# A change to a kernel

A Trainium2 kernel in raw Bass for eight cores. Each change is traced through the code before it is run; then its result is given, and at the end why.

## The inputs

From the reference program:

~~~python
kernel_name = 'mk_seq_postln_d1_jaxref_2048_d365c6'
~~~

The reference program's inputs, by name, type and shape, before any split over the cores:

~~~text
L0_attn_u: float32 [4, 4096, 2048]
L0_attn_A_factors: float32 [8, 2, 2]
L0_attn_W_b_rank: float32 [2048, 64]
L0_attn_W_b_state: float32 [64, 256]
L0_attn_W_c_rank: float32 [256, 64]
L0_attn_W_c_model: float32 [64, 2048]
L0_attn_D_vec: float32 [2048]
L0_ffn_gate_w: float32 [8192, 2048]
L0_ffn_gate_b: float32 [8192]
L0_ffn_val_w: float32 [8192, 2048]
L0_ffn_val_b: float32 [8192]
L0_ffn_out_w: float32 [2048, 8192]
L0_ffn_out_b: float32 [2048]
~~~

## The kernel

This version passes the check below. Parts that the changes do not touch are left out, as marked.

~~~python
import contextlib
import numpy as np
import ml_dtypes
import concourse.bass as bass
import concourse.mybir as mybir
# ... lines 6 to 11 stand in the diff
AF = mybir.ActivationFunctionType
ALU = mybir.AluOpType
AX = mybir.AxisListType
NCORE = 8
TOK = 2048
DM = 2048
HID = 8192
NT = 16
NK = 16
NH = 64
NJ = 2 * NH
NA = 28
NVA = 25
NG = 4
UT = 256
NU = TOK // UT
NAB = 4
INV_D = 1.0 / DM
INV_W = 1.0 / (DM * HID)
EPS = 1e-5
# ... lines 32 to 41 stand in the diff
JOBS = [(G_, i) for i in range(NA)]
for _k in range(NA):
    JOBS += [(G_, NA + _k), (V_, NA + _k), (V_, _k)]
for _i in range(2 * NA, NH):
    JOBS += [(G_, _i), (V_, _i)]
VORDER = [i for m, i in JOBS if m == V_]
VAL_AT = [[] for _ in range(NJ)]
for _q in range(NH):
    VAL_AT[_q * NVA // NH].append(_q)
OWS = NA
OWQ = OWS + 50
OW_AT = [[] for _ in range(NJ + 1)]
# ... lines 54 to 59 stand in the diff
C_SH = 64
C_T = 80
NCOL = 112
def build_program(debug=False):
    nc = bass.Bass("TRN2", target_bir_lowering=False,
                   dynamic_dma_scratch_size=4096)
    def dram_in(name, shape, dt=F32):
        return nc.dram_tensor(name, shape, dt, kind="ExternalInput").ap()
    ut_h = dram_in("ut", [NU, 2, 128, 8 * UT])
    gw_h = dram_in("gw", [NH, 128, DM])
    vw_h = dram_in("vw", [NH, 128, DM])
    ow_h = dram_in("ow", [NH, 128, DM])
    gb_h = dram_in("gb", [128, NH])
    vb_h = dram_in("vb", [128, NH])
    ob_h = dram_in("ob", [128, DM])
    dv_h = dram_in("dv", [128, NK])
    wbr_h = dram_in("wbr", [128, 1024])
    wbs_h = dram_in("wbs", [64, 256])
    wcr_h = dram_in("wcr", [128, 128])
    wcm_h = dram_in("wcm", [64, DM])
    a_h = dram_in("afac", [64, 32])
    idf_h = dram_in("idf", [128, 128])
    idb_h = dram_in("idb", [128, 128], BF16)
    out_h = nc.dram_tensor("out", [TOK, DM], F32, kind="ExternalOutput").ap()
    scr_kind = "ExternalOutput" if debug else "Internal"
# ... lines 85 to 91 stand in the diff
        return ctx.enter_context(nc.sbuf_tensor(name, shape, dt))
    cols = keep("cols", [128, NCOL])
    idf = keep("idf_s", [128, 128])
    idb = keep("idb_s", [128, 128], BF16)
    ones = keep("ones", [128, 128])
    acc_w = [keep("acc_g", [128, NH]), keep("acc_v", [128, NH])]
    acc_o = keep("acc_o", [128, NH])
    gbc = keep("gbc", [128, NH])
    vbc = keep("vbc", [128, NH])
    a_bc = keep("a_bc", [64, 32])
    rs = keep("rs", [128, 2])
    zs = keep("zs", [128, 16])
    junk = keep("junk", [128, 2048], BF16)
    wst = [keep("wst%d" % i, [128, DM]) for i in range(NWS)]
    os_ = [keep("os%d" % i, [128, DM]) for i in range(2)]
    park = keep("park", [128, TOK])
    habs = keep("habs", [128, TOK])
# ... lines 109 to 117 left out
    xq = [first("xq%d" % i, [128, DM], BF16) for i in range(2)]
    obb = first("obb", [128, DM])
    dgm = first("dgm", [128, NK, 128])
    wcm = first("wcm_s", [64, DM])
    wbr = first("wbr_s", [128, 1024])
    gbx = [first("gbx%d" % i, [128, 128]) for i in range(2)]
    t1b = [first("t1b%d" % i, [64, UT]) for i in range(2)]
    t2b = [first("t2b%d" % i, [64, UT]) for i in range(2)]
    gmat = first("gmat", [64, 64])
    dvc = first("dvc", [128, NK])
    ph1.close()
    ub = os_
    x1b = [park, habs]
    ph2 = contextlib.ExitStack()
# ... lines 132 to 138 stand in the diff
    ph2.close()
# ... lines 140 to 153 stand in the diff
    wbs = x1b[0][0:64, 0:256]
    bf0 = x1b[0][0:64, 256:512]
    bf1 = x1b[0][0:64, 512:768]
    bft = x1b[0][0:64, 768:1024]
    btT = x1b[0][:, 1024:1152]
    wcr = x1b[0][:, 1152:1280]
    pA = ctx.enter_context(nc.psum_tensor("pA", [128, 2048], F32))
    pB = ctx.enter_context(nc.psum_tensor("pB", [128, 2048], F32))
    pset = [pA, pB]
# ... lines 163 to 167 left out
    def sem(name):
        return ctx.enter_context(nc.semaphore(name))
# ... lines 170 to 179 left out
    d_ow = sems("d_ow", NOW)
    d_hs = sems("d_hs", NHS)
    d_x1 = sems("d_x1", NZ)
    d_ob = sem("d_ob")
    st_x1 = sems("st_x1", 2)
    st_h = sems("st_h", 2)
    st_oq = sems("st_oq", 2)
    st_out = sems("st_out", NZ)
# ... lines 188 to 199 left out
    v_thg = sem("v_thg")
    v_totv = sem("v_totv")
    v_thv = sem("v_thv")
    v_wq = sem("v_wq")
    v_ev = sem("v_ev")
    v_h = sem("v_h")
    v_lasth = sem("v_lasth")
    v_lastmax = sem("v_lastmax")
    v_max = sem("v_max")
# ... lines 209 to 214 stand in the diff
    v_hs = sem("v_hs")
    v_z = sem("v_z")
    v_mean = sem("v_mean")
    v_out = sem("v_out")
    a_z = sem("a_z")
    a_rs = sem("a_rs")
    a_abs = sem("a_abs")
    a_vabs = sem("a_vabs")
    a_wq = sem("a_wq")
# ... lines 224 to 228 left out
    a_hq = sem("a_hq")
    a_zs = sem("a_zs")
# ... lines 231 to 237 left out
    p_totg = sem("p_totg")
    p_totv = sem("p_totv")
    p_job = sem("p_job")
    p_lastq = sem("p_lastq")
    p_toto = sem("p_toto")
    p_mt = sem("p_mt")
    p_shrow = sem("p_shrow")
    p_ch = sem("p_ch")
    def col(i, n=1):
# ... lines 247 to 252 stand in the diff
    def sp(e):
        e.dma_start(a_bc[:, :], a_h[:, :]).then_inc(d_setup, 16)
        e.dma_start(wbs, wbs_h[:, :]).then_inc(d_setup, 16)
        e.dma_start(wcr, wcr_h[:, :]).then_inc(d_setup, 16)
        e.dma_start(idf[:, :], idf_h[:, :]).then_inc(d_setup, 16)
        e.dma_start(dvc[:, :], dv_h[:, :]).then_inc(d_setup, 16)
        e.dma_start(wbr[:, :], wbr_h[:, :]).then_inc(d_wbr, 16)
        e.dma_start(wcm[:, :], wcm_h[:, :]).then_inc(d_setup, 16)
        e.dma_start(idb[:, :], idb_h[:, :]).then_inc(d_setup, 16)
# ... lines 262 to 270 left out
        def store_x1(s):
            e.wait_ge(g_x1, s + 1)
            e.dma_start(x1_scr[s, :, :], x1b[s % 2][:, :]
                        ).then_inc(st_x1[s % 2], 16)
        def load_pa(j):
            if j >= NWS:
                e.wait_ge(a_abs, j - NWS + 1)
            e.dma_start(wst[j % NWS][:, :], gw_h[(j + NWS) % NH, :, :]
# ... lines 279 to 282 left out
        for s in range(NT):
# ... lines 284 to 288 left out
                store_x1(s - 1)
        store_x1(NT - 1)
        def load_w(j):
            e.wait_ge(v_wq, j - NWS + 1)
            e.dma_start(wst[j % NWS][:, :], w_src(j)
                        ).then_inc(d_w[j % NWS], 16)
        def load_os(n):
            if n >= 2:
                if n - 2 < NH:
# ... lines 298 to 310 stand in the diff
            e.dma_start(h_scr[VORDER[v], :, :], hb[v % 2][:, :]
                        ).then_inc(st_h[v % 2], 16)
        def load_vs(q):
            if q >= 4:
                e.wait_ge(a_vabs, q - 3)
            e.dma_start(vst[q % 4][:, :], vw_h[q, :, :]
                        ).then_inc(d_vs[q % 4], 16)
        def store_sg(i):
            e.wait_ge(a_silu, i + 1)
            e.dma_start(sg_scr[i, :, :], sg[i % 2][:, :]
                        ).then_inc(st_sg[i % 2], 16)
        def load_sg(k):
            if k == 0:
                e.wait_ge(st_sg[0], 16 * (NA // 2))
                e.wait_ge(st_sg[1], 16 * (NA // 2))
# ... lines 326 to 365 stand in the diff
        for i in range(2):
            e.wait_ge(st_x1[i], 16 * (NT // 2))
        for q in VAL_AT[0]:
            load_vs(q)
        for j in range(NWS, 7):
            load_w(j)
        oq_due, v_due = 0, 0
        for j in range(NJ):
            for n in OW_AT[j - 1] if j else ():
# ... lines 375 to 381 left out
                v_due += 1
            if j + 7 < NJ:
                load_w(j + 7)
            for q in VAL_AT[j + 1] if j + 1 < NJ else ():
                load_vs(q)
            if j == OWS - 2:
                e.wait_ge(a_vabs, NH)
            for n in OW_AT[j + 1]:
                load_os(n)
# ... lines 391 to 435 stand in the diff
        def turn(s):
            e.wait_ge(v_xq, s + 1)
            if s >= 1:
                e.wait_ge(v_srow, s)
            if s % 2 == 1:
                e.wait_ge(v_t2, min((s + 1) // 2 + 2, NU))
            for k in range(NK):
                e.transpose(p_tr[:, k * 128:(k + 1) * 128],
                                 xq[s % 2][:, k * 128:(k + 1) * 128],
# ... lines 445 to 447 left out
        def rank(b):
            if b >= 1:
                e.wait_ge(v_t2, b)
            for kt in range(NK):
                i = b % 2 * 2 + kt // 8
                if kt % 8 == 0:
                    e.wait_ge(d_ut[i], 16 * (b // 2 + 1))
                mm = e.matmul(p_t1[0:64, 0:UT],
                              wbr[:, kt * 64:(kt + 1) * 64],
                              utb[i][:, kt % 8, :],
                              start=(kt == 0), stop=(kt == NK - 1))
            mm.then_inc(p_t1s, 1)
# ... lines 460 to 465 left out
        def model(s):
            b, t = s // 2, s % 2
            tok = slice(t * 128, (t + 1) * 128)
# ... lines 469 to 474 left out
            for c in range(4):
# ... lines 476 to 478 left out
                for k in range(4 * c, 4 * c + 4):
                    mm = e.matmul(p_y_[:, k * 128:(k + 1) * 128],
# ... lines 481 to 483 left out
            mm.then_inc(p_y, 1)
# ... lines 485 to 509 left out
        turn(NT - 2)
        turn(NT - 1)
        e.wait_ge(v_totg, 1)
        e.matmul(p_t2[:, 0:1], ones[:, :], col(C_TOTG), start=True,
                 stop=True).then_inc(p_totg, 1)
        def turn_max(s0, s1, dst):
            for s in range(s0, s1):
                mm = e.transpose(dst[:, (s - s0) * 128:(s - s0 + 1) * 128],
                                 hmax[:, s * 128:(s + 1) * 128], idf[:, :])
            mm.then_inc(p_mt, 1)
        def turn_spread(s0, s1, dst):
            for s in range(s0, s1):
                mm = e.transpose(dst[:, (s - s0) * 128:(s - s0 + 1) * 128],
                                 spread[:, s * 128:(s + 1) * 128], idf[:, :])
            mm.then_inc(p_shrow, 1)
        for j in range(NJ):
            ps = pset[j % 2]
            e.wait_ge(v_wq, j + 1)
            if j == NVA:
                e.wait_ge(v_totv, 1)
                e.wait_ge(v_ev, j - 1)
                e.matmul(ps[:, 0:1], ones[:, :], col(C_TOTV), start=True,
                         stop=True).then_inc(p_totv, 1)
                e.wait_ge(v_thv, 1)
            elif j == OWQ:
                e.wait_ge(v_toto, 1)
                e.wait_ge(v_ev, j - 1)
                e.matmul(ps[:, 0:1], ones[:, :], col(C_TOTO), start=True,
# ... lines 538 to 541 left out
            elif j == 0:
                e.wait_ge(a_z, NT)
            else:
                e.wait_ge(v_srow, NT)
            for n in range(4):
                if j == 0:
                    e.wait_ge(v_xt, 4 * n + 4)
                for k in range(NK):
                    if j == NJ - 1 and n == 2 and k == 8:
                        e.wait_ge(v_lastmax, 1)
                        turn_max(0, 4, pset[0])
                    if j == NJ - 1 and n == 3 and k == 10:
                        e.wait_ge(v_bch, 1)
                        turn_spread(0, 4, pset[0][:, 512:2048])
                    mm = e.matmul(ps[:, n * 512:(n + 1) * 512],
                                  wq[j % NWQ][:, k, :],
                                  X[:, k, n * 512:(n + 1) * 512],
                                  start=(k == 0), stop=(k == NK - 1))
                if j == NJ - 1 and n < 3:
# ... lines 561 to 594 stand in the diff
        e.memset(ones[:, :], 1.0)
        e.drain()
        e.engine_nop().then_inc(v_const, 1)
        e.wait_ge(d_setup, 9 * 16)
        e.tensor_copy(bf0, wbs)
        cur, nxt = bf0, bf1
        for lvl in range(8):
            wwid = 2 ** (7 - lvl)
            vi = cur.rearrange("p (b t w) -> p b t w", t=2, w=wwid)
            vo = nxt.rearrange("p (b t w) -> p b t w", t=2, w=wwid)
            vt = bft.rearrange("p (b t w) -> p b t w", t=2, w=wwid)
            e.drain()
            for j in range(2):
                a0 = a_bc[:, lvl * 4 + j: lvl * 4 + j + 1]
                e.tensor_single_scalar(vt[:, :, j, :], vi[:, :, 0, :], a0,
                                       ALU.mult)
            e.drain()
            for j in range(2):
                a1 = a_bc[:, lvl * 4 + 2 + j: lvl * 4 + 3 + j]
                e.scalar_tensor_tensor(vo[:, :, j, :], vi[:, :, 1, :], a1,
                                       vt[:, :, j, :], ALU.mult, ALU.add)
# ... lines 616 to 618 left out
        e.drain()
# ... lines 620 to 632 left out
        def mean_x(s):
            e.wait_ge(a_z, s + 1)
            e.tensor_single_scalar(col(C_T + s % 2), rs[:, s % 2:s % 2 + 1],
                                   -INV_D, ALU.mult).then_inc(v_sum, 1)
        def finish_x(s):
            nm, rc = col(C_T + s % 2), col(C_T + 6 + s % 2)
            mx, sc = col(C_T + 8), col(C_T + 9)
            xb, zt = x1b[s % 2], ub[s % 2]
# ... lines 641 to 643 left out
            e.tensor_scalar(xb[:, :], zt[:, :], nm, rc, ALU.add, ALU.mult)
            e.drain()
            e.tensor_reduce(mx, xb[:, :], AX.X, ALU.max,
                            apply_absolute_value=True)
            e.drain()
            e.tensor_scalar(col(C_GXI + s), mx, 1e-5, 1.0 / 127.0, ALU.max,
                            ALU.mult)
            e.drain()
            e.reciprocal(sc, col(C_GXI + s))
            e.drain()
            e.tensor_scalar(zt[:, :], xb[:, :], sc, MAGIC, ALU.mult, ALU.add)
            e.drain()
            if s >= 2:
                e.wait_ge(p_xt, s - 1)
            e.tensor_single_scalar(xq[s % 2][:, :], zt[:, :], MAGIC,
                                   ALU.subtract)
            e.tensor_copy(gbx[s % 2][:, :], col(C_GXI + s)
                          .to_broadcast([128, 128])).then_inc(v_xq, 1)
# ... lines 662 to 668 left out
        e.tensor_single_scalar(dvc[:, :], dvc[:, :], 1.0, ALU.add)
        e.drain()
        for k in range(NK):
            op = e.tensor_single_scalar(dgm[:, k, :], idf[:, :],
                                        dvc[:, k:k + 1], ALU.mult)
        op.then_inc(v_dgm, 1)
        take_t2(0)
        for s in range(NT):
# ... lines 677 to 684 left out
        put_xt(NT - 2)
        put_xt(NT - 1)
        def threshold(base, total):
            e.tensor_scalar(col(base), total, INV_W, 1e-5, ALU.mult, ALU.max)
            e.drain()
            e.reciprocal(col(base + 1), col(base))
            e.drain()
        e.wait_ge(a_abs, NPA)
        e.tensor_reduce(col(C_TOTG), acc_w[0][:, :], AX.X, ALU.add
# ... lines 694 to 697 left out
        def value_sums():
            e.wait_ge(a_vabs, NH)
            e.tensor_reduce(col(C_TOTV), acc_w[1][:, :], AX.X, ALU.add
                            ).then_inc(v_totv, 1)
            e.wait_ge(p_totv, 1)
            threshold(C_TV, pset[NVA % 2][:, 0:1])
            e.engine_nop().then_inc(v_thv, 1)
            e.tensor_single_scalar(vbc[:, :], vbc[:, :], col(C_TVI), ALU.mult)
        e.wait_ge(st_x1[1], 16 * (NT // 2))
        e.wait_ge(st_x1[0], 16 * (NT // 2))
        e.memset(hmax[:, :], 0.0)
        def clip_w(j):
            e.wait_ge(a_wq, j + 1)
            if j >= NWQ:
                e.wait_ge(p_job, j - NWQ + 1)
            e.tensor_scalar(wq[j % NWQ][:, :, :].rearrange("p k h -> p (k h)"),
                            wst[j % NWS][:, :].bitcast(I32), 1.0, -1.0,
                            ALU.min, ALU.max).then_inc(v_wq, 1)
        def clip_ow(c):
            n, b = NH + c, c // 2
# ... lines 718 to 728 stand in the diff
                            ).then_inc(v_toto, 1)
            e.wait_ge(p_toto, 1)
            threshold(C_TO, pset[OWQ % 2][:, 0:1])
            e.engine_nop().then_inc(v_tho, 1)
        def take_max(v):
            e.wait_ge(a_habs, v + 1)
            e.tensor_tensor(hmax[:, :], hmax[:, :], habs[:, :], ALU.max
                            ).then_inc(v_max, 1)
        clip_w(0)
        clip_w(1)
        v = 0
        for j in range(NJ):
            mat, i = JOBS[j]
            if j + 2 < NJ:
                clip_w(j + 2)
            if j >= 1 and JOBS[j - 1][0] == V_:
                take_max(v - 1)
            if j == NVA - 1:
                value_sums()
            if j == OWQ - 1:
                out_w_sums()
            if j >= 1:
# ... lines 751 to 756 stand in the diff
            ps = pset[j % 2]
            if mat == G_:
                b = i % 2 if i < NA else 0
                if 2 <= i < NA + 2:
                    e.wait_ge(st_sg[i % 2], 16 * (i // 2))
                e.tensor_tensor(sg[b][:, :], ps[:, :], srow[:, :],
                                ALU.mult).then_inc(v_ev, 1)
            else:
                h = hb[v % 2]
                if v >= 2:
                    e.wait_ge(st_h[v % 2], 16 * (v // 2))
                e.tensor_tensor(h[:, :], ps[:, :], srow[:, :], ALU.mult
                                ).then_inc(v_ev, 1)
                if i < NA:
                    gate = sg[1]
                    e.wait_ge(d_sg, 16 * (i + 1))
                else:
                    gate = sg[0]
                    e.wait_ge(a_silu, i + 1)
                e.drain()
                e.scalar_tensor_tensor(h[:, :], h[:, :], vbc[:, i:i + 1],
                                       gate[:, :], ALU.add, ALU.mult
                                       ).then_inc(v_h, 1)
# ... lines 780 to 785 stand in the diff
            if n < 3:
                e.wait_ge(p_lastq, n + 1)
            else:
                e.wait_ge(p_job, NJ)
            if n == 0:
                e.wait_ge(st_h[(NH - 1) % 2], 16 * ((NH - 1) // 2))
            e.tensor_tensor(h[:, t], pset[(NJ - 1) % 2][:, t], srow[:, t],
                            ALU.mult)
            if n == 0:
                e.wait_ge(a_silu, NH)
            e.drain()
            op = e.scalar_tensor_tensor(h[:, t], h[:, t],
                                        vbc[:, NH - 1:NH], sg[0][:, t],
                                        ALU.add, ALU.mult)
# ... lines 800 to 803 left out
        def max_last(n):
            t = slice(n * 512, (n + 1) * 512)
            e.wait_ge(a_lastabs, n + 1)
            e.tensor_tensor(hmax[:, t], hmax[:, t], habs[:, t], ALU.max
                            ).then_inc(v_lastmax, 1)
        def scales(s0, s1, src):
            ns = s1 - s0
            mh = col(C_MH + s0, ns)
            s2 = col(C_S2 + s0, ns)
            sh = col(C_SH + s0, ns)
# ... lines 814 to 816 left out
            e.drain()
            e.tensor_scalar(mh, mh, col(C_TV), 1e-5, ALU.mult, ALU.max)
            e.drain()
            e.tensor_single_scalar(s2, mh, 1.0 / 127.0, ALU.mult)
            e.drain()
            e.reciprocal(sh, s2)
            e.drain()
            e.tensor_single_scalar(sh, sh, col(C_TV), ALU.mult)
            e.tensor_single_scalar(s2, s2, col(C_TO), ALU.mult)
            e.drain()
            e.tensor_copy(spread[:, s0 * 128:s1 * 128]
                          .rearrange("p (s t) -> p s t", t=128),
                          sh.unsqueeze(2).to_broadcast([128, ns, 128])
                          ).then_inc(v_bch, 1)
        def take_shrow(s0, s1, src):
# ... lines 832 to 868 stand in the diff
                e.tensor_scalar(zt[:, :], zt[:, :], col(C_T + 12 + t),
                                col(C_T + 20 + t), ALU.add, ALU.mult
                                ).then_inc(v_out, 1)
        take_last(0)
        max_last(0)
        take_last(1)
        e.wait_ge(p_mt, 1)
        scales(0, 4, pset[0])
        max_last(1)
        take_last(2)
        e.wait_ge(p_shrow, 1)
        take_shrow(0, 4, pset[0][:, 512:2048])
        scale_h(0)
# ... lines 882 to 908 stand in the diff
            e.activation(out, var, AF.Ln, bias=col(C_EPS), scale=INV_D)
            e.drain()
            return e.activation(out, out, AF.Exp, scale=-0.5)
        e.wait_ge(v_const, 1)
        def sum_gw(j):
            e.wait_ge(d_w[j % NWS], slot_count(j, NWS))
            x = wst[j % NWS]
            if j > NH - NWS:
                e.wait_ge(a_abs, j)
            e.activation(x[:, :] if j < NH - NWS else junk[:, :], x[:, :], AF.Abs,
                         accum_out=acc_w[0][:, j:j + 1]).then_inc(a_abs, 1)
        for s in range(NT):
# ... lines 921 to 924 left out
            e.activation(ub[s % 2][:, :], p_y_[:, :], AF.Identity,
                         accum_out=rs[:, s % 2:s % 2 + 1]).then_inc(a_z, 1)
# ... lines 927 to 930 left out
            e.wait_ge(a_abs, NAB * s + NAB)
            var = col(C_T + 4 + s % 2)
            e.activation(junk[:, :], ub[s % 2][:, :], AF.Square,
                         bias=col(C_T + s % 2), accum_out=var)
            rstd(col(C_T + 6 + s % 2), var).then_inc(a_rs, 1)
        e.wait_ge(v_thg, 1)
        def round_w(j):
            inv = C_TGI if JOBS[j][0] == G_ else C_TVI
            if JOBS[j] == (V_, NA):
                e.wait_ge(v_thv, 1)
            e.wait_ge(d_w[j % NWS], slot_count(NPA + j - NWS, NWS))
            e.activation(wst[j % NWS][:, :].bitcast(I32), wst[j % NWS][:, :],
                         AF.Identity, scale=col(inv)).then_inc(a_wq, 1)
        def sum_ow(n):
            e.wait_ge(d_os[n % 2], slot_count(n, 2))
            e.activation(os_[n % 2][:, :], os_[n % 2][:, :], AF.Abs,
                         accum_out=acc_o[:, n:n + 1]).then_inc(a_oa, 1)
        def round_ow(n):
            c = n - NH
            e.wait_ge(d_os[n % 2], slot_count(n, 2))
            if c == 0:
# ... lines 952 to 966 stand in the diff
        for j in range(NJ):
            if j + 3 < NJ:
                round_w(j + 3)
            for q in VAL_AT[j]:
                e.wait_ge(d_vs[q % 4], slot_count(q, 4))
                e.activation(vst[q % 4][:, :], vst[q % 4][:, :], AF.Abs,
                             accum_out=acc_w[1][:, q:q + 1]
                             ).then_inc(a_vabs, 1)
            for n in OW_AT[j]:
                if n < NH:
                    sum_ow(n)
                else:
                    round_ow(n)
            mat, i = JOBS[j]
            if mat == G_:
                b = i % 2 if i < NA else 0
                e.wait_ge(v_ev, j + 1)
                e.activation(sg[b][:, :], sg[b][:, :], AF.Silu,
# ... lines 985 to 990 stand in the diff
                        e.wait_ge(v_lasth, n + 1)
                    else:
                        e.wait_ge(v_h, NH)
                    if n == 3:
                        round_h(0)
                    t = slice(n * 512, (n + 1) * 512)
                    e.activation(habs[:, t], hb[v % 2][:, t], AF.Abs
                                 ).then_inc(a_lastabs, 1)
            else:
                e.wait_ge(v_h, v + 1)
                if v >= 1:
                    e.wait_ge(v_max, v)
# ... lines 1003 to 1025 stand in the diff
            e.wait_ge(v_xq, s + 1)
            e.tensor_tensor(x1b[s % 2][:, :], x1b[s % 2][:, :], obb[:, :],
                            ALU.add).then_inc(g_x1, 1)
    with nc.Block() as block:
        @block.sync
        def _(eng):
            sp(eng)
        @block.tensor
        def _(eng):
            pe(eng)
# ... lines 1036 to 1047 left out
def kernel(L0_attn_u, L0_attn_A_factors, L0_attn_W_b_rank, L0_attn_W_b_state,
# ... lines 1049 to 1056 left out
    u = c(f32(L0_attn_u).reshape(-1, DM))
    def hid_tiles(w):
        return c(w.reshape(NH, 128, NK, 128).transpose(0, 3, 2, 1)
                 .reshape(NH, 128, DM))
    shared = dict(
        gw=hid_tiles(f32(L0_ffn_gate_w)),
        vw=hid_tiles(f32(L0_ffn_val_w)),
        ow=c(f32(L0_ffn_out_w).T).reshape(NH, 128, DM),
        gb=c(f32(L0_ffn_gate_b).reshape(NH, 128).T),
        vb=c(f32(L0_ffn_val_b).reshape(NH, 128).T),
        ob=c(np.broadcast_to(f32(L0_ffn_out_b).reshape(1, DM), (128, DM))),
# ... lines 1068 to 1082 left out
    for i in range(NCORE):
# ... lines 1084 to 1086 left out
        in_maps.append(dict(ut=ut, **shared))
    res = run_bass_kernel_spmd(_NC_CACHE, in_maps, core_ids=list(range(NCORE)))
    out = np.concatenate(
        [np.asarray(r["out"], dtype=np.float32) for r in res.results], axis=0)
    return out.reshape(4, 4096, DM)
~~~

## The check

Each version is built for the chip and then run in the instruction-level simulator with its race detector on. The run must end, and the outputs must be finite and agree with the reference within bounds. A version can fail by a data race, a semaphore race, a deadlock, NaN or inf, wrong values, a read of memory that it has not written, or a refusal by the build. The simulator fills memory that was never written with NaN and refuses most reads of bytes that still belong to an earlier tile.

## Change 1, to the kernel above

~~~diff
--- before.py
+++ after.py
@@ -6,6 +6,7 @@
 from concourse.bass_utils import run_bass_kernel_spmd
 F32 = mybir.dt.float32
 BF16 = mybir.dt.bfloat16
+F16 = mybir.dt.float16
 FP8 = mybir.dt.float8e4
 I32 = mybir.dt.int32
 BF = ml_dtypes.bfloat16
@@ -32,10 +33,9 @@
 MAGIC = 12582912.0
 NWS = 4
 NWQ = 4
-NOW = 4
+NOW = 3
 NHS = 4
-NHQ = 20
-NZ = 6
+NZ = 4
 (C_EPS, C_TG, C_TGI, C_TV, C_TVI, C_TO, C_TOI, C_ISV, C_TOTG, C_TOTV,
  C_TOTO, C_ISO) = range(12)
 G_, V_ = 0, 1
@@ -54,6 +54,53 @@
 for _q in range(NH):
     OW_AT[OWS + _q * 50 // NH].append(_q)
     OW_AT[OWQ + _q * (NJ - 5 - OWQ) // NH].append(NH + _q)
+B11, B21, T2, T1, T3, B22, T4, B12 = range(8)
+PRODUCTS = ["A11", "A12", "S2", "S1", "S3", "S4", "A22"]
+NPR = len(PRODUCTS)
+FIRST = [(0, 1, i) for i in range(16)]
+for _c in range(4):
+    FIRST += [(0, 2, 4 * _c + i) for i in range(4)]
+    if _c:
+        FIRST += [(0, "S1", _c - 1), (0, "S2", _c - 1)]
+FIRST += [(0, "S1", 3), (0, "S2", 3)]
+SUM4 = range(4)
+SLOTS = {}
+for _g in range(NG):
+    for _p in range(NPR):
+        SLOTS[_g, _p] = []
+    if _g + 1 < NG:
+        _n = _g + 1
+        _c1 = [(_n, 1, i) for i in range(16)]
+        _c2 = [(_n, 2, i) for i in range(16)]
+        _sums = [(_n, q, i) for q in ("S1", "S2", "S3") for i in SUM4]
+        if _g == 0:
+            SLOTS[_g, 3] = _c1[:12]
+            SLOTS[_g, 4] = _c1[12:] + _c2[:8]
+            SLOTS[_g, 5] = _c2[8:]
+            SLOTS[_g, 6] = _sums + [(_n, "S4", i) for i in SUM4]
+        else:
+            SLOTS[_g, 1] = _c1[:8]
+            SLOTS[_g, 2] = _c1[8:]
+            SLOTS[_g, 3] = _c2[:8]
+            SLOTS[_g, 4] = _c2[8:]
+            SLOTS[_g, 5] = _sums
+            SLOTS[_g, 6] = [(_n, "S4", i) for i in SUM4]
+SLOTS[0, 2] = [(0, "S3", i) for i in SUM4]
+SLOTS[0, 3] = [(0, "S4", i) for i in SUM4] + SLOTS[0, 3]
+STEPS = list(FIRST)
+for _g in range(NG):
+    for _p in range(NPR):
+        STEPS += SLOTS[_g, _p]
+RAWS = [x for x in STEPS if x[1] in (1, 2)]
+SUMS = [x for x in STEPS if x[1] not in (1, 2)]
+NRAW = {x: n + 1 for n, x in enumerate(RAWS)}
+NSUM = {x: n + 1 for n, x in enumerate(SUMS)}
+HOME = [dict(A11=0, A12=1, S2=2, S1=3, A21=4, S3=4, S4=5, A22=6, F=7)]
+for _g in range(1, NG):
+    _h = HOME[-1]
+    HOME.append(dict(A11=_h["F"], A12=_h["A12"], A21=_h["A11"], S3=_h["A11"],
+                     A22=_h["S2"], S1=_h["S1"], S2=_h["S3"], S4=_h["S4"],
+                     F=_h["A22"]))
 C_GXI = 16
 C_MH = 32
 C_S2 = 48
@@ -85,7 +132,7 @@
     x1_scr = nc.dram_tensor("x1_scr", [NT, 128, DM], F32, kind=scr_kind).ap()
     sg_scr = nc.dram_tensor("sg_scr", [NA, 128, TOK], F32, kind=scr_kind).ap()
     h_scr = nc.dram_tensor("h_scr", [NH, 128, TOK], F32, kind=scr_kind).ap()
-    oq_scr = nc.dram_tensor("oq_scr", [NH // 2, 128, 4, 2, 512], FP8,
+    oq_scr = nc.dram_tensor("oq_scr", [NH // 2, 128, NPR, 1024], FP8,
                             kind=scr_kind).ap()
     ctx = contextlib.ExitStack()
     def keep(name, shape, dt=F32):
@@ -132,7 +179,7 @@
     def second(name, shape, dt=F32):
         return ph2.enter_context(nc.sbuf_tensor(name, shape, dt))
     wq = [second("wq%d" % i, [128, NK, 128], BF16) for i in range(NWQ)]
-    oqb = [second("oqb%d" % i, [128, 4, 2, 512], FP8) for i in range(2)]
+    oqb = [second("oqb%d" % i, [128, 8, 1024], FP8) for i in range(2)]
     sg = [second("sg0", [128, TOK]), park]
     hb = [second("hb%d" % i, [128, TOK]) for i in range(2)]
     hmax = second("hmax", [128, TOK])
@@ -140,14 +187,14 @@
     p12.close()
     def third(name, shape, dt=F32):
         return ctx.enter_context(nc.sbuf_tensor(name, shape, dt))
-    hq = [third("hq%d" % i, [128, 4, 512], BF16) for i in range(NHQ)]
-    hs = [wst[i][:, :].rearrange("p (k t) -> p k t", t=512)
-          for i in range(NHS)]
+    hq = [third("hq%d" % i, [128, 32, 256], F16) for i in range(8)]
+    hs = [wst[i // 2][:, i % 2 * 1024:(i % 2 + 1) * 1024]
+          .rearrange("p (k t) -> p k t", t=512) for i in range(NHS)]
     owb = [os_[i][:, :].bitcast(FP8)[:, 0:8192]
-           .rearrange("p (k d) -> p k d", d=512) for i in range(2)]
-    owb += [third("owb%d" % i, [128, 16, 512], FP8)[:, :, :]
-            for i in range(2, NOW)]
-    zb = [third("zb%d" % i, [128, DM]) for i in range(NZ)]
+           .rearrange("p (k d) -> p k d", d=1024) for i in range(2)]
+    zb_ = third("zb3", [128, DM])
+    owb += [third("owb2", [128, 8, 1024], FP8)[:, :, :]]
+    zb = [wst[2], wst[3], habs, zb_]
     shrow = park
     spread = habs
     vst = [os_[0], os_[1], hb[0], hb[1]]
@@ -209,6 +256,8 @@
     v_toto = sem("v_toto")
     v_tho = sem("v_tho")
     v_oq = sem("v_oq")
+    v_ot = sem("v_ot")
+    v_sum4 = sem("v_sum4")
     v_mh = sem("v_mh")
     v_bch = sem("v_bch")
     v_shrow = sem("v_shrow")
@@ -247,6 +296,8 @@
         return cols[:, i:i + n]
     def w_src(j):
         return (gw_h if JOBS[j][0] == G_ else vw_h)[JOBS[j][1], :, :]
+    def ow_row(c):
+        return c // 2 + 32 * (c % 2)
     def slot_count(i, n):
         return 16 * (i // n + 1)
     NPA = NH
@@ -298,13 +349,14 @@
                     e.wait_ge(a_oa, n - 1)
                 else:
                     e.wait_ge(v_oq, n - 2 - NH + 1)
-            e.dma_start(os_[n % 2][:, :], ow_h[n % NH, :, :]
+            row = n if n < NH else ow_row(n - NH)
+            e.dma_start(os_[n % 2][:, :], ow_h[row, :, :]
                         ).then_inc(d_os[n % 2], 16)
         def store_oq(b):
-            e.wait_ge(v_oq, 2 * b + 2)
+            e.wait_ge(v_ot, b + 1)
             e.dma_start(
-                oq_scr[b].rearrange("p n k d -> p (n k d)"),
-                oqb[b % 2][:, :, :, :].rearrange("p n k d -> p (n k d)")
+                oq_scr[b].rearrange("p q d -> p (q d)"),
+                oqb[b % 2][:, 0:NPR, :].rearrange("p q d -> p (q d)")
             ).then_inc(st_oq[b % 2], 16)
         def store_h(v):
             e.wait_ge(v_h, v + 1)
@@ -326,40 +378,26 @@
             else:
                 e.wait_ge(v_h, VORDER.index(k - 1) + 1)
             e.dma_start(sg[1][:, :], sg_scr[k, :, :]).then_inc(d_sg, 16)
-        def load_x1(g, t):
-            n = 4 * g + t
-            if n >= NZ:
-                e.wait_ge(st_out[n % NZ], 16 * (n // NZ))
-            e.dma_start(zb[n % NZ][:, :], x1_scr[n, :, :]
-                        ).then_inc(d_x1[n % NZ], 16)
-        def load_hs(q):
-            if q >= NHS:
-                e.wait_ge(a_hq, q - NHS + 1)
-            g, c = q // 16, q % 16
-            if g == 0:
-                done = 1 + max(VORDER.index(i) for i in range(4 * c, 4 * c + 4))
-                for i in range(2):
-                    e.wait_ge(st_h[i], 16 * ((done + 1 - i) // 2))
-            e.dma_start(hs[q % NHS][:, :, :],
-                        h_scr[4 * c:4 * c + 4, :, g * 512:(g + 1) * 512]
-                        .rearrange("k p t -> p k t")
-                        ).then_inc(d_hs[q % NHS], 16)
+        def load_x1(s):
+            if s >= NZ:
+                e.wait_ge(st_out[s % NZ], 16 * (s // NZ))
+            e.dma_start(zb[s % NZ][:, :], x1_scr[s, :, :]
+                        ).then_inc(d_x1[s % NZ], 16)
         def load_ow(w):
+            b = w % 4 * 8
             if w >= NOW:
-                e.wait_ge(p_ch, 4 * (w - NOW) + 4)
-            else:
+                e.wait_ge(p_ch, w - NOW + 1)
+            if w < 4:
                 for i in range(2):
                     e.wait_ge(st_oq[i], 16 * 4 * (w + 1))
-            b = w % 4 * 8
-            e.dma_start(owb[w % NOW][:, :, :]
-                        .rearrange("p (b k) d -> p b (k d)", k=2),
-                        oq_scr[b:b + 8, :, w // 4 % 4]
-                        .rearrange("b p k d -> p b (k d)")
+            e.dma_start(owb[w % NOW],
+                        oq_scr[b:b + 8, :, w // 4 % NPR, :]
+                        .rearrange("b p d -> p b d")
                         ).then_inc(d_ow[w % NOW], 16)
-        def store_out(n):
-            e.wait_ge(v_out, n + 1)
-            e.dma_start(out_h[n * 128:(n + 1) * 128, :], zb[n % NZ][:, :]
-                        ).then_inc(st_out[n % NZ], 16)
+        def store_out(s):
+            e.wait_ge(v_out, s + 1)
+            e.dma_start(out_h[s * 128:(s + 1) * 128, :], zb[s % NZ][:, :]
+                        ).then_inc(st_out[s % NZ], 16)
         e.wait_ge(p_y, NT)
         e.wait_ge(v_xq, NT)
         e.wait_ge(p_xt, NT)
@@ -391,45 +429,34 @@
             if j >= NA and JOBS[j][0] == G_ and JOBS[j][1] < 2 * NA:
                 load_sg(JOBS[j][1] - NA)
             if j == NJ - 2:
-                e.wait_ge(v_oq, NH)
+                e.wait_ge(v_ot, NH // 2)
                 load_ow(0)
-                e.wait_ge(v_wq, NJ)
-                for q in range(NHS):
-                    load_hs(q)
                 load_ow(1)
         store_h(NH - 1)
         e.wait_ge(p_job, NJ)
+        e.wait_ge(v_bch, 2)
         load_ow(2)
-        load_ow(3)
-        for q in range(NHS, 16):
-            load_hs(q)
-            if q == 9:
-                e.wait_ge(v_bch, 2)
-            if q >= 9 and q % 2 == 1:
-                load_x1(0, (q - 9) // 2)
+        e.wait_ge(v_shrow, 2)
+        for s in range(4):
+            load_x1(s)
         for g in range(NG):
-            for n in range(4):
-                if n == 0 and g >= 1:
-                    for t in range(4):
-                        store_out(4 * (g - 1) + t)
-                if n == 1 and g >= 1:
-                    for t in range(2, 4):
-                        load_x1(g, t)
-                if n == 2 and g + 1 < NG:
-                    for t in range(2):
-                        load_x1(g + 1, t)
-                for e8 in range(8):
-                    w = (g * 4 + n) * 4 + e8 // 2 + NOW
-                    if e8 % 2 == 0 and w < NG * 4 * 4:
+            for p in range(NPR):
+                for c in range(4):
+                    w = (g * NPR + p) * 4 + c + NOW
+                    if w < NG * NPR * 4:
                         load_ow(w)
-                    if g + 1 < NG:
-                        if n == 2 and e8 >= 4:
-                            load_hs((g + 1) * 16 + e8 - 4)
-                        if n == 3:
-                            for c in range(4 + e8 * 2, min(6 + e8 * 2, 16)):
-                                load_hs((g + 1) * 16 + c)
-        for t in range(4):
-            store_out(4 * (NG - 1) + t)
+                    if p == 6 and c == 3:
+                        store_out(4 * g)
+                        store_out(4 * g + 1)
+                    if p == 0 and c >= 1 and c <= 2 and g >= 1:
+                        load_x1(4 * g + c - 1)
+                    if p == 1 and c == 1 and g >= 1:
+                        store_out(4 * g - 2)
+                        store_out(4 * g - 1)
+                    if p == 1 and c >= 2 and g >= 1:
+                        load_x1(4 * g + c)
+        for s in range(NT - 2, NT):
+            store_out(s)
         for i in range(NZ):
             e.wait_ge(st_out[i], 16 * len(range(i, NT, NZ)))
     def pe(e):
@@ -561,34 +588,40 @@
                     mm.then_inc(p_lastq, 1)
             mm.then_inc(p_job, 1)
         for g in range(NG):
-            for n in range(4):
-                d = g * 4 + n
+            for p, quad in enumerate(PRODUCTS):
+                d = g * NPR + p
                 ps = pset[d % 2]
                 if d == 1:
                     e.wait_ge(v_shrow, 2)
                 if d >= 2:
-                    e.wait_ge(v_z, 4 * (d - 1))
-                for c in range(16):
-                    q = g * 16 + c
-                    w = d * 4 + c // 4
-                    if d == 0 and c == 4:
+                    e.wait_ge(v_z, d - 1)
+                fresh = quad in ("A11", "A12", "S1")
+                a = hq[HOME[g][quad]]
+                for c in range(4):
+                    w = d * 4 + c
+                    if d == 0 and c == 1:
                         e.wait_ge(v_lastmax, 4)
                         turn_max(4, NT, pset[1])
-                    if d == 0 and c == 9:
+                    if d == 0 and c == 2:
                         e.wait_ge(v_bch, 2)
                         turn_spread(4, NT, pset[1])
-                    if c % 4 == 0:
-                        e.wait_ge(d_ow[w % NOW], slot_count(w, NOW))
-                    if n == 0:
-                        e.wait_ge(a_hq, q + 1)
-                    for k in range(4):
-                        kt = c * 4 + k
-                        for t in range(4):
-                            mm = e.matmul(
-                                ps[:, t * 512:(t + 1) * 512],
-                                hq[q % NHQ][:, k, t * 128:(t + 1) * 128],
-                                owb[w % NOW][:, kt % 16, :],
-                                start=(kt == 0), stop=(kt == NH - 1))
+                    e.wait_ge(d_ow[w % NOW], slot_count(w, NOW))
+                    if quad not in ("A11", "A12", "A22"):
+                        e.wait_ge(v_sum4, NSUM[g, quad, c])
+                    for k in range(8):
+                        kt = 8 * c + k
+                        if quad in ("A11", "A12", "A22") and k % 2 == 0:
+                            e.wait_ge(a_hq, NRAW[g, int(quad[2]), kt // 2])
+                        for t in range(2):
+                            for n in range(2):
+                                at = t * 1024 + n * 512
+                                mm = e.matmul(
+                                    ps[:, at:at + 512],
+                                    a[:, kt, t * 128:(t + 1) * 128],
+                                    owb[w % NOW][:, k, n * 512:(n + 1) * 512],
+                                    start=fresh and kt == 0,
+                                    stop=kt == 31,
+                                    skip_group_check=not fresh)
                     mm.then_inc(p_ch, 1)
     def dve(e):
         e.memset(col(C_EPS), float(EPS))
@@ -718,11 +751,24 @@
             e.wait_ge(a_oq, c + 1)
             if c % 2 == 0 and b >= 2:
                 e.wait_ge(st_oq[b % 2], 16 * (b // 2))
-            e.tensor_scalar(oqb[b % 2][:, :, c % 2, :],
+            slots = slice(0, 8, 7) if c % 2 == 0 else slice(1, 6, 4)
+            e.tensor_scalar(oqb[b % 2][:, slots, :],
                             os_[n % 2][:, :].bitcast(I32)
-                            .rearrange("p (n d) -> p n d", d=512), 1.0, -1.0,
+                            .rearrange("p (n d) -> p n d", d=1024), 1.0, -1.0,
                             ALU.min, ALU.max, saturate=False
                             ).then_inc(v_oq, 1)
+        def combine_ow(b):
+            def minus(out, x, y):
+                return e.tensor_tensor(
+                    oqb[b % 2][:, out, :], oqb[b % 2][:, x, :],
+                    oqb[b % 2][:, y, :], ALU.subtract, saturate=False)
+            e.drain()
+            minus(T1, B12, B11)
+            minus(T3, B22, B12)
+            e.drain()
+            minus(T2, B22, T1)
+            e.drain()
+            minus(T4, B21, T2).then_inc(v_ot, 1)
         def out_w_sums():
             e.wait_ge(a_oa, NH)
             e.tensor_reduce(col(C_TOTO), acc_o[:, :], AX.X, ALU.add
@@ -751,6 +797,8 @@
                 for n in OW_AT[j - 1]:
                     if n >= NH:
                         clip_ow(n - NH)
+                        if n % 2 == 1:
+                            combine_ow((n - NH) // 2)
             if j == NJ - 1:
                 break
             e.wait_ge(p_job, j + 1)
@@ -780,6 +828,8 @@
                 v += 1
         for n in OW_AT[NJ - 1]:
             clip_ow(n - NH)
+            if n % 2 == 1:
+                combine_ow((n - NH) // 2)
         def take_last(n):
             t = slice(n * 512, (n + 1) * 512)
             h = hb[(NH - 1) % 2]
@@ -832,37 +882,59 @@
             e.tensor_copy(shrow[:, s0 * 128:s1 * 128],
                           src[:, 0:(s1 - s0) * 128]).then_inc(v_shrow, 1)
             e.drain()
-        def scale_h(q):
-            g = q // 16
-            e.wait_ge(d_hs[q % NHS], slot_count(q, NHS))
-            e.tensor_tensor(hs[q % NHS].bitcast(I32), hs[q % NHS],
+        def scale_h(r):
+            g, half, i = RAWS[r]
+            e.wait_ge(d_hs[r % NHS], slot_count(r, NHS))
+            e.tensor_tensor(hs[r % NHS].bitcast(I32), hs[r % NHS],
                             shrow[:, g * 512:(g + 1) * 512].unsqueeze(1)
-                            .to_broadcast([128, 4, 512]), ALU.mult
+                            .to_broadcast([128, 2, 512]), ALU.mult
                             ).then_inc(v_hs, 1)
-        def take_z(g, n):
-            d = g * 4 + n
-            for t in range(4):
-                s = 4 * g + t
-                zt = zb[s % NZ]
-                if t == 0:
-                    e.wait_ge(p_ch, 16 * (d + 1))
-                if n == 0:
+        def make(step):
+            g, what, i = step
+            if what in (1, 2):
+                scale_h(NRAW[step] - 1)
+                return
+            at = HOME[g]
+            one, other, op = {"S1": ("A21", "A22", ALU.add),
+                              "S2": ("S1", "A11", ALU.subtract),
+                              "S3": ("A11", "A21", ALU.subtract),
+                              "S4": ("A12", "S2", ALU.subtract)}[what]
+            e.wait_ge(a_hq, max(NRAW[g, int(q[2]), 4 * i + 3]
+                                for q in (one, other) if q[0] == "A"))
+            k = slice(8 * i, 8 * i + 8)
+            e.drain()
+            e.tensor_tensor(hq[at[what]][:, k, :], hq[at[one]][:, k, :],
+                            hq[at[other]][:, k, :], op
+                            ).then_inc(v_sum4, 1)
+        TARGET = [(0, 0), (0, 0), (0, 1), (1, 1), (1, 1), (0, 1), (1, 0)]
+        def take_z(g, p):
+            half, dh = TARGET[p]
+            d = g * NPR + p
+            e.drain()
+            e.wait_ge(p_ch, 4 * (d + 1))
+            for t in range(2):
+                s = 4 * g + 2 * half + t
+                if p in (0, 3):
                     e.wait_ge(d_x1[s % NZ], slot_count(s, NZ))
-                e.scalar_tensor_tensor(
-                    zt[:, n * 512:(n + 1) * 512],
-                    pset[d % 2][:, t * 512:(t + 1) * 512], col(C_S2 + s),
-                    zt[:, n * 512:(n + 1) * 512], ALU.mult, ALU.add,
-                    accum_out=zs[:, t * 4 + n:t * 4 + n + 1]
-                ).then_inc(v_z, 1)
-        def norm(g):
-            nm = col(C_T + 12, 4)
-            e.drain()
-            e.tensor_reduce(nm, zs[:, :].rearrange("p (t n) -> p t n", n=4),
+                z = zb[s % NZ][:, dh * 1024:(dh + 1) * 1024]
+                n = g % 2 * 8 + (2 * half + t) * 2 + dh
+                op = e.scalar_tensor_tensor(
+                    z, pset[d % 2][:, t * 1024:(t + 1) * 1024],
+                    col(C_S2 + s), z, ALU.mult, ALU.add,
+                    accum_out=zs[:, n:n + 1])
+            op.then_inc(v_z, 1)
+        def mean_z(g, half):
+            nm = col(C_T + 12 + 2 * half, 2)
+            n = g % 2 * 8 + half * 4
+            e.drain()
+            e.tensor_reduce(nm, zs[:, n:n + 4]
+                            .rearrange("p (t n) -> p t n", n=2),
                             AX.X, ALU.add)
             e.drain()
             e.tensor_single_scalar(nm, nm, -INV_D, ALU.mult
                                    ).then_inc(v_mean, 1)
-            for t in range(4):
+        def norm(g, half):
+            for t in range(2 * half, 2 * half + 2):
                 s = 4 * g + t
                 zt = zb[s % NZ]
                 e.wait_ge(a_zs, s + 1)
@@ -882,27 +954,37 @@
         take_last(3)
         max_last(2)
         max_last(3)
-        for q in range(1, 6):
-            scale_h(q)
+        for step in FIRST[1:6]:
+            make(step)
         e.wait_ge(p_mt, 2)
         scales(4, NT, pset[1])
-        for q in range(6, 11):
-            scale_h(q)
+        for step in FIRST[6:10]:
+            make(step)
         e.wait_ge(p_shrow, 2)
         take_shrow(4, NT, pset[1])
-        for q in range(11, 16):
-            scale_h(q)
+        for step in FIRST[10:26]:
+            make(step)
+        take_z(0, 0)
+        for step in FIRST[26:]:
+            make(step)
         for g in range(NG):
-            for n in range(4):
-                if g + 1 < NG:
-                    if n == 2:
-                        for c in range(4):
-                            scale_h((g + 1) * 16 + c)
-                    if n == 3:
-                        for c in range(4, 16):
-                            scale_h((g + 1) * 16 + c)
-                take_z(g, n)
-            norm(g)
+            for p in range(NPR):
+                if p >= 1 and (g, p) != (0, 1):
+                    take_z(g, p - 1)
+                if p == 0 and g >= 1:
+                    take_z(g - 1, 6)
+                    mean_z(g - 1, 1)
+                if p == 6:
+                    mean_z(g, 0)
+                for step in SLOTS[g, p]:
+                    make(step)
+                if p == 0 and g >= 1:
+                    norm(g - 1, 1)
+                if p == 6:
+                    norm(g, 0)
+        take_z(NG - 1, 6)
+        mean_z(NG - 1, 1)
+        norm(NG - 1, 1)
     def act(e):
         def rstd(out, var):
             e.drain()
@@ -952,15 +1034,35 @@
                 e.wait_ge(v_tho, 1)
             e.activation(os_[n % 2][:, :].bitcast(I32), os_[n % 2][:, :],
                          AF.Identity, scale=col(C_TOI)).then_inc(a_oq, 1)
-        def round_h(q):
-            e.wait_ge(v_hs, q + 1)
-            if q == 0:
+        def load_hs(r):
+            g, half, i = RAWS[r]
+            k = 32 * (half - 1) + 2 * i
+            if g == 0:
+                done = 1 + max(VORDER.index(k), VORDER.index(k + 1))
+                for x in range(2):
+                    e.wait_ge(st_h[x], 16 * ((done + 1 - x) // 2))
+            if r >= NHS:
+                e.wait_ge(a_hq, r - NHS + 1)
+            e.dma_start(hs[r % NHS],
+                        h_scr[k:k + 2, :, g * 512:(g + 1) * 512]
+                        .rearrange("k p t -> p k t")
+                        ).then_inc(d_hs[r % NHS], 16)
+        def round_h(r):
+            g, half, i = RAWS[r]
+            e.wait_ge(v_hs, r + 1)
+            if r == 0:
                 e.wait_ge(p_job, NJ)
-            if q >= NHQ:
-                old = q - NHQ
-                e.wait_ge(p_ch, ((old // 16) * 4 + 3) * 16 + old % 16 + 1)
-            e.activation(hq[q % NHQ][:, :, :], hs[q % NHS].bitcast(I32),
-                         AF.Copy).then_inc(a_hq, 1)
+            x = hs[r % NHS].bitcast(I32)
+            for n in range(2):
+                op = e.activation(
+                    hq[HOME[g]["A%d%d" % (n + 1, half)]][:, 2 * i:2 * i + 2, :],
+                    x[:, :, n * 256:(n + 1) * 256], AF.Copy)
+            op.then_inc(a_hq, 1)
+            if r >= 1 and r - 1 + NHS < len(RAWS):
+                load_hs(r - 1 + NHS)
+        for j in range(3):
+            round_w(j)
+        v = 0
         for j in range(3):
             round_w(j)
         v = 0
@@ -985,6 +1087,9 @@
                              bias=gbc[:, i:i + 1], scale=col(C_TG)
                              ).then_inc(a_silu, 1)
             elif j == NJ - 1:
+                e.wait_ge(v_wq, NJ)
+                for r in range(NHS):
+                    load_hs(r)
                 e.wait_ge(v_max, v)
                 for n in range(4):
                     if n < 3:
@@ -1003,23 +1108,32 @@
                 e.activation(habs[:, :], hb[v % 2][:, :], AF.Abs
                              ).then_inc(a_habs, 1)
                 v += 1
-        for q in range(1, 16):
-            round_h(q)
+        def square(s):
+            t = s % 4
+            e.wait_ge(v_mean, s // 2 + 1)
+            var = col(C_T + 16 + t)
+            if s > 0:
+                e.wait_ge(a_zs, s)
+            e.activation(junk[:, :], zb[s % NZ][:, :], AF.Square,
+                         bias=col(C_T + 12 + t), accum_out=var)
+            rstd(col(C_T + 20 + t), var).then_inc(a_zs, 1)
+        seen = 32
+        for r in range(1, seen):
+            round_h(r)
         for g in range(NG):
-            if g + 1 < NG:
-                for c in range(16):
-                    round_h((g + 1) * 16 + c)
-            e.wait_ge(v_mean, g + 1)
-            for t in range(4):
-                s = 4 * g + t
-                var = col(C_T + 16 + t)
-                if s == 0:
-                    e.wait_ge(a_abs, NPA)
-                else:
-                    e.wait_ge(a_zs, s)
-                e.activation(junk[:, :], zb[s % NZ][:, :], AF.Square,
-                             bias=col(C_T + 12 + t), accum_out=var)
-                rstd(col(C_T + 20 + t), var).then_inc(a_zs, 1)
+            for p in range(NPR):
+                if p == 0 and g >= 1:
+                    square(4 * g - 2)
+                    square(4 * g - 1)
+                if p == 6:
+                    square(4 * g)
+                    square(4 * g + 1)
+                for step in SLOTS[g, p]:
+                    if step[1] in (1, 2):
+                        round_h(seen)
+                        seen += 1
+        square(NT - 2)
+        square(NT - 1)
     def pool(e):
         e.wait_ge(d_ob, 16)
         for s in range(NT):
~~~

### Trace

1. Hunks in order.
- Constants: adds F16; NOW becomes 3, NZ becomes 4, NHQ goes. Adds slot names, PRODUCTS, FIRST/SLOTS/RAWS/SUMS and HOME.
- `oq_scr` becomes [32,128,7,1024]; `oqb` becomes [128,8,1024] FP8; `hq` becomes 8 tiles [128,32,256] F16. `hs` becomes halves of wst[0..1]; `owb` has 3 tiles; `zb` is wst[2], wst[3], habs, zb3.
- Semaphores `v_ot` and `v_sum4` are added; `ow_row` reorders rows.
- sp: load_os, store_oq, load_x1, load_ow and store_out are rewritten; load_hs moves to ACT.
- pe: the last phase runs 7 products per group, accumulating in pA/pB.
- dve: clip_ow slots, combine_ow, make, take_z, mean_z, norm.
- act: load_hs, round_h, a block `for j in range(3): round_w(j)` / `v = 0`, a load_hs prologue, square.

2. Space. Old third phase: hq 20*4096 = 81920, owb 2*8192 = 16384, zb 6*8192 = 49152, sum 147456 bytes per partition. New: hq 8*16384 = 131072, owb2 8192, zb3 8192, sum 147456. The totals are equal. In the second phase, oqb goes from 2*4096 to 2*8192, which is 8 KiB more. The printed second-phase tiles are wq 16 KiB, oqb 16, sg0 8, hb 16 and hmax 8, so 64 KiB. The tiles shared with the first phase are left out, so that total cannot be formed. No growth is visible at the third-phase peak.

3. clip_ow slots. `slice(0, 8, 7)` picks 0 and 7, which are B11 and B12. `slice(1, 6, 4)` picks 1 and 5, B21 and B22. The input is [128,2,1024], so the shapes agree. `ow_row` gives c=0 → 0 and c=1 → 32, so even and odd c are the two contraction halves. combine_ow drains between dependent steps. T1 = B12-B11, T3 = B22-B12, T2 = B22-T1, T4 = B21-T2. The b reuse wait `st_oq[b % 2], 16 * (b // 2)` stands at even c, before any write of that buffer.

4. Do the products sum right? g=0: d=0 is A11 on pA, fresh; d=2 (S2*T2) adds to it; d=4 (S3*T3) adds; d=6 (A22*T4) adds. d=1 (A12) is fresh on pB, d=3 (S1) is fresh on pB, d=5 (S4*B22) adds to S1*T1. TARGET sends p0 and p1 to (0,0), p2 and p5 to (0,1), p3 and p4 to (1,1), p6 to (1,0), which is a Winograd scheme. For g=1, d=7 is A11 on pB, so the parity swaps consistently. PE waits `v_z` d-1 and take_z increments it once, so the bank is read before the next write to it.

5. hq and hs reuse. load_hs(r) waits `a_hq` r-3, which follows the rounding of r-4. The prologue waits `v_wq` NJ before writing wst[0..1], so the last clip has read them. habs as zb[2] is filled after `v_shrow` 2, which follows `p_shrow` 2, when the transposes of spread are complete.

6. The act hunk. The added lines are `for j in range(3):`, `round_w(j)`, `v = 0`; the unchanged context right below is again `for j in range(3):`, `round_w(j)`, `v = 0`. Only the upper copy carries plus signs, and no copy is removed. So ACT issues round_w(0), (1), (2), (0), (1), (2) before the job loop. Does anything make the second pass harmless?

7. Each round_w(j) of the two passes waits only on `d_w[j % NWS]` at `slot_count(NPA + j - NWS, NWS)`. For j=0 that is 16*(60//4+1) = 256 on d_w[0], already met by the first call. For j=0 to 2 there is no `v_thv` wait. The second call therefore starts with no wait on DVE. It reads and writes wst[0] in place: `e.activation(wst[j % NWS][:, :].bitcast(I32), wst[j % NWS][:, :], ...)`.

8. The reader: clip_w(0) on DVE does `e.wait_ge(a_wq, j + 1)`, so a_wq >= 1, met by the first round_w(0). It then reads wst[0] into wq[0]. The second round_w(0) on ACT writes wst[0] after raising a_wq to 3 in the first pass, with no wait on `v_wq`. Nothing orders the read against that write. clip_w(1) with wst[1] is the same: a_wq >= 2 against the fifth rounding. The Trainium skill describes engines as separate instruction streams ordered only by semaphores, so an unsynchronised read and write of these bytes is a real hazard.

9. The count also shifts. a_wq stands at 6 after both passes. clip_w(3) waits a_wq >= 4, met by the second round_w(0), while round_w(3) that writes wst[3] makes a_wq 7. That read of wst[3] is unordered with its rounding. Likewise load_w(4) on sp waits `v_wq` 1 and DMAs into wst[0], which can meet the second round_w(0). Every later clip runs three counts loose.

10. Could it be a semaphore fault or a hang first? All a_wq increments come from ACT's one stream, so no wait on a_wq is met by differing increments. The extra counts only loosen waits, so nothing stops. The values would also go wrong, since the second pass reads small integers' bits as float32 and rounds them to about zero, but the unordered access comes before any output is compared.

11. Weighing. The Winograd part, the slot maps and the buffer reuse checked above close on the printed lines. The doubled round_w prologue is on every schedule an unordered ACT write of wst[0] against the DVE read in clip_w(0), early in the job loop. The forecast is that the race detector reports a data race on wst before the wrong values could be compared.

Verdict before the run: it fails with a data race (chance of passing: 3 in 100).

### Result

The version failed with a data race.

~~~text
RaceCondition: Single-core race (core 0)
READ(wst0) without proper synchronization with prior op WRITE(wst0) which is Activation instruction #129, but this READ is only synchronized with Activation instructions through #128.
Prior Instruction I-17667 : ACT Activation out=[dt.int32@wst0_set:[[2048, 128], [1, 2048]]] in=[dt.float32@wst0_set:[[2048, 128], [1, 2048]], 0, dt.float32@cols_set+2:[[112, 128], [1, 1]], 0] func=ActivationFunctionType.Identity  update:S[a_wq]++1
Current Instruction I-17673 : ACT Activation out=[dt.int32@wst0_set:[[2048, 128], [1, 2048]]] in=[dt.float32@wst0_set:[[2048, 128], [1, 2048]], 0, dt.float32@cols_set+2:[[112, 128], [1, 1]], 0] func=ActivationFunctionType.Identity  update:S[a_wq]++1
~~~

## Trying a fix

Step 6 found the doubled prologue, and steps 7 to 9 its missing order. The message names ACT activations I-17667 and I-17673 on wst0, both raising a_wq: the first and second round_w(0). Without a wait on its own engine's completion, the second's READ is synchronized only through Activation #128, not the prior WRITE, #129. One prologue must remain.

~~~diff
--- before.py
+++ after.py
@@ -1064,7 +1064,4 @@
             round_w(j)
         v = 0
-        for j in range(3):
-            round_w(j)
-        v = 0
         for j in range(NJ):
             if j + 3 < NJ:
~~~

One pass over weights 0 to 2 remains, so a_wq counts one per job again and each clip_w(j) waits for its own rounding. Nothing else depends on the extra pass. The new risk is what the early stop hid: the last phase never ran, and overlaps of the hq tiles with second-phase tiles rest partly on left-out allocations. The checked waits and product sums make a pass likely. Chance of passing: 88 in 100.

The patched version passed the check.

The run confirms that one prologue pass is enough and that the last phase, which the first run never reached, passes the same check; the patched version was not run on a chip. The patch cures the fault by removing the repeated work. It adds no wait and gives up no overlap and no part of the Winograd change. The forecast's layout risk rested partly on left-out allocations. No other printed place repeats the slip.

## Why change 1 failed

The deciding rule comes from the message: the race detector does not take issue order on one engine as synchronization of a read with an earlier write. Before the change, each tile was rounded in place once, and the `d_w` wait ordered that read after the load.

A chip is likely harmed (not run). The Trainium skill (VectorE: DVE Perf Modes) measured stale reads between consecutive operations, and on the Vector engine one operation in between removed them, so it does not settle the ACT pair. But the loosened counts let DVE clip a tile before its rounding, with no order across the engines, and integer bits get rounded again.

The trace in hindsight. Steps 6 and 7 gave the doubled prologue and the wait already met. Steps 8 and 11 expected the race between "an unordered ACT write of wst[0] against the DVE read in clip_w(0)"; the report was of two ACT roundings. The DVE pair is unordered too, but was not reported. Step 11 is also false in "early in the job loop": both `round_w` passes and `clip_w(0)` stand before the job loops of their engines. Step 10 is false in "rounds them to about zero": the bits of int32 -1 or other small negatives are a float32 NaN pattern, so only non-negative values go near zero. The 256, the a_wq of 6 and 7 and both sums of 147456 recount correctly. The patched version has neither the doubled pass nor the loosened counts. Step 2 left the second-phase total open over left-out lines; the version was built, so it fits.

To carry over. When a change moves code next to an in-place loop, read the unchanged context lines for a second copy, and check that each repeat of an in-place operation is ordered after its own earlier write, by a wait or by a drain as in `rstd`, even on one engine.
